# A change to a kernel

A Trainium2 kernel in raw Bass. Each change is traced through the code before it is run; then its result is given, and at the end why.

## The inputs

From the reference program:

~~~python
kernel_name = 'mk_conv_seq_d4_conv_nchw16_r4_045031'
~~~

The reference program's inputs, by name, type and shape:

~~~text
x: float32 [16, 16, 32, 32]
L0_conv_pn_g: float32 [1024]
L0_conv_pn_b: float32 [1024]
L0_conv_Wqk_p: float32 [1024, 2048]
L0_conv_Wv_p: float32 [1024, 1024]
L0_conv_conv_p_w: float32 [128, 1, 3, 3]
L0_conv_conv_p_b: float32 [128]
L0_conv_Wout_p: float32 [1024, 1024]
L0_conv_pln_g: float32 [1024]
L0_conv_pln_b: float32 [1024]
L0_conv_Wqk_w: float32 [1024, 2048]
L0_conv_wn_g: float32 [16384]
L0_conv_wn_b: float32 [16384]
L0_conv_Wv_w: float32 [16384, 1024]
L0_conv_conv_w_w: float32 [128, 1, 3, 3]
L0_conv_conv_w_b: float32 [128]
L0_conv_Wout_w: float32 [1024, 16384]
L1_conv_w1: float32 [16, 16, 3, 3]
L1_conv_b1: float32 [16]
L1_conv_w2: float32 [16, 16, 3, 3]
L1_conv_b2: float32 [16]
L2_conv_w1: float32 [16, 16, 3, 3]
L2_conv_b1: float32 [16]
L2_conv_w2: float32 [16, 16, 3, 3]
L2_conv_b2: float32 [16]
L3_conv_alpha_param: float32 []
L3_conv_beta_param: float32 []
~~~

## The kernel

This version passes the check below. Parts that the changes do not touch are left out, as marked.

~~~python
from contextlib import ExitStack
import concourse.bass as bass
from concourse import mybir
F32 = mybir.dt.float32
FR = mybir.dt.float32r
ALU = mybir.AluOpType
ACT = mybir.ActivationFunctionType
AX = mybir.AxisListType
P = 128
B, C, S = 16, 16, 32
HEADS = 8
PS = 8
PPW = S // PS
TOK = B * PPW * PPW
PD = PS * PS * C
WD = S * S * C
DH = PD // HEADS
KC = PD // P
TT = TOK // P
NBLK = TT * HEADS
BL = B // TT
G = 4
RG = S // G
WP = S + 2
ROWF = WP * B
ROW = S * B
NSLOT = 4
SLOTF = KC * 1024
PREFIX = ["q", "V0", "V1", "k", "V2", "V3", "V4", "v", "V5", "V6", "V7", "wq", "wk", "o"]
NV = WD // P // KC
NO = WD // 1024
V_FIRST = 8
STEPS = 10
NCH = 4
CC = C // NCH
HALF = ROW // 2
SLOTS = STEPS * NCH
LOOP_FROM = NCH + 3
LOOPS = (SLOTS + 1 - LOOP_FROM) // NCH
LOOP_END = LOOP_FROM + NCH * LOOPS
LN_EPS, D_EPS, DT = 1e-5, 1e-6, 0.01
LN2 = 0.6931471805599453
NCONV = 4
WB = 8
WAVES = S // WB
NPIECE = 4
QUAD = 32
def columns(w, layer):
    return (0 if w == 0 else WB * w - 1 - layer), (S if w == WAVES - 1 else WB * (w + 1) - 1 - layer)
def convs_after(s):
    if s == NO - 1:
        return [(WAVES - 1, layer) for layer in range(NCONV)]
    return [(w, s - G + 1 - G * w) for w in range(WAVES - 1) if 0 <= s - G + 1 - G * w < NCONV]
def halo_rows(eng, copy, shifts, w, layer, source, waits, halo_sem):
    a_, b_ = columns(w, layer)
    src, halo = source
    at = slice(a_ * B, b_ * B)
    cols = lambda part, g0, g1, dw: src[part, g0:g1, a_ + dw:b_ + dw, :].rearrange("p g w b -> p g (w b)")
    for semaphore, count in waits:
        eng.wait_ge(semaphore, count)
    for dw in shifts:
        copy(halo[dw * QUAD:(dw + 1) * QUAD, 1:G, at], cols(slice(P - QUAD, P), 0, G - 1, dw)).then_inc(halo_sem, 1)
    for n, dw in enumerate(shifts):
        eng.wait_ge(halo_sem, (w * NCONV + layer) * 2 * len(shifts) + n + 1)
        copy(halo[dw * QUAD:dw * QUAD + C, 0:G - 1, at], cols(slice(0, C), 1, G, dw)).then_inc(halo_sem, 1)
def pairs_done(w, layer, h):
    return (w * NCONV // 2 + layer // 2) * 2 + h + 1
PARAMS = [("pn_g", KC), ("pn_b", KC), ("pln_g", KC), ("pln_b", KC), ("wn_g", P), ("wn_b", P),
# ... lines 69 to 74 left out
NPARAM = _at
UX = ((1, "SV"), (-1, "-SV"))
UY = ((0, "2DV"), (1, "DV"), (-1, "DV"))
UXY = ((2, "DS"), (1, "2DS"), (-1, "-2DS"), (-2, "-DS"))
UYY = ((0, "6DD"), (1, "4DD"), (-1, "4DD"), (2, "DD"), (-2, "DD"))
UXX = ((0, "-2SS"), (2, "SS"), (-2, "SS"))
MATS = ["SV", "-SV", "DV", "2DV", "SS", "-2SS", "DS", "2DS", "-2DS", "-DS", "DD", "4DD", "6DD"]
NF = (S - 2) * B
EDGE_BANK = (3, 4, 0, 1)
NVM = 2 * len(MATS) * P
def build(nc, x_patch, x_window, x_conv, params, wqk_p, wv_p, wout_p, wqk_w, wv_w, wout_w,
          conv_band, conv_halo, vmats, edge, out):
    with ExitStack() as ctx:
        def sb(name, cols):
            return ctx.enter_context(nc.sbuf_tensor(name, [P, cols], F32))
        def sem(name):
            return ctx.enter_context(nc.semaphore(name))
        with ExitStack() as shared:
            vmr = shared.enter_context(nc.sbuf_tensor("vmr", [P, NVM], FR))
            u_parts = shared.enter_context(nc.sbuf_tensor("u_parts", [P, 2 * NCH * ROWF], FR))
        ring = sb("ring", NSLOT * SLOTF)
        prm = sb("prm", NPARAM)
        ones = sb("ones", P)
        xw = sb("xw", P * B + B)
        xa = sb("xa", G * ROWF)
        reg_a = sb("reg_a", 2048)
        reg_b = sb("reg_b", 2048)
        reg_c = sb("reg_c", 2048)
        reg_d = sb("reg_d", G * ROWF)
        reg_e = sb("reg_e", 2048)
        reg_f = sb("reg_f", 2048)
        reg_g = sb("reg_g", 2048)
        small = sb("small", 896)
        bank = ctx.enter_context(nc.psum_tensor("bank", [P, 8, 512], F32))
        def par(name):
            a, b = COL[name]
            return prm[:, a:b]
        ident = par("ident")
        pick = par("mask")
        slot = [ring[:, r * SLOTF:(r + 1) * SLOTF].rearrange("p (k n) -> p k n", k=KC) for r in range(NSLOT)]
        fl = reg_a[:, :].rearrange("p (k t) -> p k t", k=KC)
        prob = reg_a[:, :].rearrange("p (i k) -> p i k", i=NBLK)
        sq = reg_b[:, :].rearrange("p (k t) -> p k t", k=KC)
# ... lines 118 to 123 left out
        wsq = reg_g[:, :].rearrange("p (k b) -> p k b", b=B)
        pf_t = reg_g[:, :].rearrange("p (i t) -> p i t", i=NBLK)
        xwk = xw[:, 0:P * B].rearrange("p (k b) -> p k b", b=B)
# ... lines 127 to 129 left out
        def sm(cols):
            at[0] += cols
            return small[:, at[0] - cols:at[0]]
        rstd_p, patch_part, patch_part2 = (reg_c[:, n * TOK:(n + 1) * TOK] for n in range(1, 4))
        wsum, wsq_sum, wrstd, pl_sum, pl_sq_sum, pl_rstd = (sm(B) for _ in range(6))
        pl = sm(KC * B)
        pl_sq = reg_f[:, 0:KC * B]
        pln = sm(KC * 2 * B)
        negmax, psum_exp, pinv = sm(NBLK), sm(NBLK), sm(NBLK)
        logit, lmax, wexp, wwt, omd, fct, line, ds, nds = (sm(2) for _ in range(9))
        eps_ln = sm(1)
# ... lines 141 to 143 left out
        ld_patch, ld_prm, ld_win, ld_img = sem("ld_patch"), sem("ld_prm"), sem("ld_win"), sem("ld_img")
        ld_slot = [sem(f"ld_slot{r}") for r in range(NSLOT)]
        ld_band, ld_vm = sem("ld_band"), sem("ld_vm")
        pe = {n: sem("pe_" + n) for n in (
            "slot_used", "patch_mean", "patch_var", "win_mean", "pool", "win_var", "pl_mean", "pl_var", "qkv",
            "scores", "vt", "pt", "attn", "out", "ds", "conv", "fld1", "fld2", "edge", "chunk")}
        ve = {n: sem("ve_" + n) for n in (
            "order", "consts", "patch_part", "patch_centred", "fl", "win_sums", "win_centred", "win_sq_sums", "xw", "pl_sums",
            "pl_sq_sums", "pln", "negmax", "prob", "pf", "dsl", "stage", "conv", "bank_turn", "img",
            "clip1", "clip2", "num", "slope", "outer", "cross", "kh", "diff", "clipd", "u", "scales", "fin", "halo", "u_in")}
        ac = {n: sem("ac_" + n) for n in (
            "order", "patch_sq", "patch_std", "fl", "win_sq", "win_std", "pl_std", "qkv", "vt", "exp", "pt", "rows",
            "wwk", "wv", "conv", "p2", "sqr", "lnw", "psq", "w15", "lnd", "inv", "low_end", "ends", "x3", "pad", "hi", "halo", "u_in")}
        po = {n: sem("po_" + n) for n in ("zero", "stat", "bandz", "pick", "vm", "padz", "lo", "cxy", "m", "absum", "hn")}
        ld_last, st_out = [sem(f"ld_last{n}") for n in range(NPIECE)], sem("st_out")
        block = ctx.enter_context(nc.Block())
        stat = reg_e
        STATF = KC * B + B
        stat_v = [reg_e[:, 1024 + m * STATF:1024 + (m + 1) * STATF] for m in range(4)]
        CB = (RG + 2) * C
        bands = reg_c[:, 0:3 * NCONV * CB].rearrange("p (m n) -> p m n", n=CB)
        hmats = xw[:, 0:2 * NCONV * P].rearrange("p (m n) -> p m n", n=P)
        halo_of = {0: reg_e[:, :].rearrange("p (g n) -> p g n", g=G), 1: reg_f[:, :].rearrange("p (g n) -> p g n", g=G)}
        def halo_source(layer):
            return (xa4, halo_of[0]) if layer % 2 == 0 else (xb4, halo_of[1])
        def halo_waits(w, layer):
            if layer == 0:
                return [(ve["stage"], G * (w + 1)), (po["zero"], 4)]
            before = ve if layer % 2 == 0 else ac
            return [(before["conv"], pairs_done(w, layer - 1, 1))]
        la = [NVM + 2 * NCH * ROWF]
        def arena(cols):
            la[0] += cols
            return ring[:, la[0] - cols:la[0]]
# ... lines 178 to 186 left out
        vm = ring[:, la[0]:la[0] + NVM]
        fld = dual(5 * NF)
        p2, cxy, mxy, slope = dual(NF), dual(NF), dual(NF), dual(NF)
# ... lines 190 to 196 left out
        def bank_set(q):
            return 5 - 5 * q
        def fields_in(q, n, m=1):
            return bank[:, bank_set(q) + n:bank_set(q) + n + m, 0:NF]
        def mat(name, first):
            n = MATS.index(name) + (0 if first else len(MATS))
            return vmr[:, n * P:(n + 1) * P]
        def slot_ready(eng, k):
            eng.wait_ge(ld_slot[k % NSLOT], 16 * (k // NSLOT + 1))
        k0 = len(PREFIX)
        k1 = k0 + NV - V_FIRST
        U_PREFIX = V_FIRST + 2
        U_V = U_PREFIX + NV - V_FIRST
        U_ALL = U_V + NO
        released, n_v = [], 0
        for kind in PREFIX:
            if kind in ("q", "k", "v"):
                released.append((pe["qkv"], 4 * (("q", "k", "v").index(kind) + 1)))
            elif kind == "o":
                released.append((pe["out"], 4))
            else:
                n_v += 1
                released.append((pe["slot_used"], n_v))
        @block.sync
        def _(sp):
            sp.dma_start(reg_a[:, :], x_patch).then_inc(ld_patch, 16)
            sp.dma_start(xw[:, 0:P * B], x_window).then_inc(ld_win, 16)
            vslot = 0
            for k, kind in enumerate(PREFIX + ["V"] * NSLOT):
                if k >= NSLOT:
                    sp.wait_ge(*released[k - NSLOT])
                if kind in ("q", "k"):
                    n0 = 0 if kind == "q" else PD
                    src = wqk_p.rearrange("(p k) n -> p k n", k=KC)[:, :, n0:n0 + PD]
                elif kind == "v":
                    src = wv_p.rearrange("(p k) n -> p k n", k=KC)
                elif kind == "o":
                    src = wout_p.rearrange("(h d) n -> d h n", d=DH)
                elif kind in ("wq", "wk"):
                    src = wqk_w[("wq", "wk").index(kind)].rearrange("p (k n) -> p k n", k=KC)
                else:
                    src = wv_w[vslot].rearrange("p (k n) -> p k n", k=KC)
                    vslot += 1
                sp.dma_start(slot[k % NSLOT], src).then_inc(ld_slot[k % NSLOT], 16)
            with sp.Fori(1, (NV - V_FIRST) // NSLOT) as i:
                for m in range(NSLOT):
                    sp.wait_ge(pe["slot_used"], i * NSLOT + (U_PREFIX + m - NSLOT + 1))
                    r = (k0 + m) % NSLOT
                    sp.dma_start(ring[:, r * SLOTF:(r + 1) * SLOTF], wv_w[i * NSLOT + (V_FIRST + m)]).then_inc(ld_slot[r], 16)
            with sp.Fori(0, NO // NSLOT - 1) as i:
                for m in range(NSLOT):
                    sp.wait_ge(pe["slot_used"], i * NSLOT + (U_V + m - NSLOT + 1))
                    r = (k1 + m) % NSLOT
                    sp.dma_start(ring[:, r * SLOTF:(r + 1) * SLOTF], wout_w[i * NSLOT + m]).then_inc(ld_slot[r], 16)
            for s_ in range(NO - NSLOT, NO):
                sp.wait_ge(pe["slot_used"], U_V + s_ - NSLOT + 1)
                r = (k1 + s_) % NSLOT
                if s_ < NO - 1:
                    sp.dma_start(ring[:, r * SLOTF:(r + 1) * SLOTF], wout_w[s_]).then_inc(ld_slot[r], 16)
            for n in range(NPIECE):
                sp.dma_start(ring[:, r * SLOTF + n * SLOTF // NPIECE:r * SLOTF + (n + 1) * SLOTF // NPIECE],
                             wout_w[NO - 1, :, n * SLOTF // NPIECE:(n + 1) * SLOTF // NPIECE]).then_inc(ld_last[n], 16)
            sp.wait_ge(pe["slot_used"], U_ALL)
            sp.dma_start(vm, vmats).then_inc(ld_vm, 16)
            sp.dma_start(edge_m, edge).then_inc(ld_vm, 16)
            for x in range(NCH):
                sp.wait_ge(ve["fin"], x + 1)
                sp.dma_start(out[x * P:(x + 1) * P, :], x3[:, x, :]).then_inc(st_out, 16)
            sp.wait_ge(st_out, 16 * NCH)
        @block.tensor
        def _(te):
            def used(ins):
                ins.then_inc(pe["slot_used"], 1)
            def all_sum(dst, src, ready, value, signal):
                te.wait_ge(ready, value)
                te.matmul(dst, ones[:, :], src, start=True, stop=True).then_inc(pe[signal], 1)
            def project_t(k, first, between=None):
                slot_ready(te, k)
                for h in range(HEADS):
                    if h == HEADS // 2 and between:
                        between()
                    n = first + h // 2
                    if h % 2 == 0 and n >= 2:
                        te.wait_ge(ac["qkv"], n - 1)
                    for c in range(KC):
                        if first == 0 and h == 0:
                            te.wait_ge(ac["fl"], c + 1)
                        ins = te.matmul(bank[:, 4 + n % 2, (h % 2) * TOK:(h % 2 + 1) * TOK],
                                        slot[k % NSLOT][:, c, h * DH:(h + 1) * DH], fl[:, c, :],
                                        start=(c == 0), stop=(c == KC - 1))
                    if h % 2 == 1:
                        ins.then_inc(pe["qkv"], 1)
            def thin(k, lhs, b_, n0, start, stop, pieces=False):
                for c in range(KC):
                    if pieces and c % (KC // NPIECE) == 0:
                        te.wait_ge(ld_last[c // (KC // NPIECE)], 16)
                    for j in range(4):
                        ins = te.matmul(bank[32 * j:32 * j + 32, b_, n0:n0 + 256], lhs(c),
                                        slot[k % NSLOT][:, c, 256 * j:256 * j + 256],
                                        start=start and c == 0, stop=stop and c == KC - 1, skip_group_check=True)
                return ins
            def v_slot(s):
                k = PREFIX.index(f"V{s}")
                slot_ready(te, k)
                used(thin(k, lambda c: xw[:, (s * KC + c) * B:(s * KC + c) * B + 2 * B], 7, 0, s == 0, False))
            te.wait_ge(ve["consts"], 1)
            te.wait_ge(ld_prm, 16)
            all_sum(bank[:, 0, 0:TOK], patch_part, ve["patch_part"], 1, "patch_mean")
            all_sum(bank[:, 2, 0:B], wsum, ve["win_sums"], 1, "win_mean")
            te.wait_ge(ve["win_sums"], 2)
            te.matmul(bank[:, 3, :], par("pool"), reg_g[:, 0:512], start=True, stop=True).then_inc(pe["pool"], 1)
            all_sum(bank[:, 1, 0:TOK], patch_part2, ve["patch_part"], 2, "patch_var")
            def window_sums():
                te.wait_ge(ve["patch_centred"], 1)
                all_sum(bank[:, 0, 0:B], wsq_sum, ve["win_sq_sums"], 1, "win_var")
                all_sum(bank[:, 1, 0:B], pl_sum, ve["pl_sums"], 1, "pl_mean")
            project_t(PREFIX.index("q"), 0, window_sums)
            te.wait_ge(ve["xw"], 1)
            v_slot(0)
            v_slot(1)
            all_sum(bank[:, 2, 0:B], pl_sq_sum, ve["pl_sq_sums"], 1, "pl_var")
            project_t(PREFIX.index("k"), 4)
            for n in range(2, 5):
                v_slot(n)
# ... lines 321 to 326 left out
                    ins = te.matmul(bank[:, 4 + n % 2, :], fl[:, c, t * P:(t + 1) * P],
                                    slot[kv % NSLOT][:, c, half * 512:(half + 1) * 512], start=(c == 0), stop=(c == KC - 1))
                ins.then_inc(pe["qkv"], 1)
            te.wait_ge(ac["pl_std"], 1)
            te.wait_ge(ve["pln"], 1)
            te.wait_ge(ac["qkv"], 8)
            for i in range(NBLK):
                t, h = i // HEADS, i % HEADS
# ... lines 335 to 358 left out
            for i in range(NBLK):
# ... lines 360 to 363 left out
                                prob_t[:, i, :], start=True, stop=True, skip_group_check=True)
                if i % 4 == 3:
                    ins.then_inc(pe["attn"], 1)
            for k, n0 in ((PREFIX.index("wq"), 0), (PREFIX.index("wk"), 256)):
                slot_ready(te, k)
                used(thin(k, lambda c: pln[:, c * 2 * B:(c + 1) * 2 * B], 6, n0, True, True))
            ko = PREFIX.index("o")
            slot_ready(te, ko)
            te.wait_ge(ve["pf"], 4)
# ... lines 373 to 380 left out
            te.wait_ge(ve["dsl"], 2)
            te.matmul(bank[:, 3, 0:64], reg_b[:, 0:P], ident.rearrange("p (g b) -> p g b", g=G)[:, :, 0:B],
                      start=True, stop=True).then_inc(pe["ds"], 1)
            with te.Fori(0, (NV - V_FIRST) // NSLOT) as i:
                for m in range(NSLOT):
                    te.wait_ge(ld_slot[(k0 + m) % NSLOT], i * 16 + 16 * ((k0 + m) // NSLOT + 1))
                    te.wait_ge(po["stat"], i * NSLOT + (m + 1))
                    used(thin(k0 + m, lambda c: stat_v[m][:, c * B:(c + 2) * B], 7, 0, False, False))
            def conv(w, layer):
                a_, b_ = columns(w, layer)
                src, halo = halo_source(layer)
                out_ = lambda g: bank[:, g, 0:(b_ - a_) * B]
                for g in range(G):
                    if layer % 2:
                        te.wait_ge(ac["conv"], pairs_done(w, layer - 1, g // 2))
                    elif layer:
                        te.wait_ge(ve["conv"], pairs_done(w, layer - 1, g // 2))
                    elif w:
                        te.wait_ge(ve["conv"], pairs_done(w - 1, NCONV - 1, g // 2))
                    for dw in range(3):
                        te.matmul(out_(g), bands[:, layer * 3 + dw, C:C + P],
                                  src[:, g, a_ + dw:b_ + dw, :], start=(dw == 0), stop=False)
                te.wait_ge(ac["halo"], 2 * (w * NCONV + layer + 1))
                te.wait_ge(ve["halo"], 4 * (w * NCONV + layer + 1))
                for g in range(G):
                    te.matmul(out_(g), hmats[0:6 * C, layer + (NCONV if g == G - 1 else 0), :], halo[0:6 * C, g, a_ * B:b_ * B],
                              start=False, stop=True).then_inc(pe["conv"], 1)
            def chunk_rows(x, g, half):
                w0 = half * S // 2
                return te.matmul(bank[QUAD * g:QUAD * (g + 1), 4 + x, (1 - half) * HALF:(2 - half) * HALF],
                                 pick[:, x * QUAD:(x + 1) * QUAD],
                                 xa4[:, g, 1 + w0:1 + w0 + S // 2, :], start=True, stop=True, skip_group_check=True)
# ... lines 413 to 440 left out
            def stencil(dst, part, first, terms, high):
                p3 = part.rearrange("p (w b) -> p w b", b=B)
                for n, (off, m) in enumerate(terms):
                    last = te.matmul(dst[:, 0:NF], mat(m, first), p3[:, 2 + off:S + off, :],
                                     start=(high and n == 0), stop=(not high and n == len(terms) - 1))
                return last
# ... lines 447 to 481 left out
        def _(v):
            n_order = [0]
            def then(ins):
                n_order[0] += 1
                ins.then_inc(ve["order"], 1)
                v.wait_ge(ve["order"], n_order[0])
            def kb(row, k):
                return row.unsqueeze(1).to_broadcast([P, k, row.shape[1]])
            then(v.memset(ones[:, :], 1.0))
            then(v.memset(eps_ln, LN_EPS))
            then(v.memset(xw[:, P * B:], 0.0))
            v.memset(pln, 0.0).then_inc(ve["consts"], 1)
            v.wait_ge(ve["consts"], 1)
            v.wait_ge(ld_patch, 16)
            v.tensor_reduce(patch_part, fl.rearrange("p k t -> p t k"), AX.X, ALU.add).then_inc(ve["patch_part"], 1)
            v.wait_ge(ld_win, 16)
            v.tensor_reduce(wsum, xwk.rearrange("p k b -> p b k"), AX.X, ALU.add).then_inc(ve["win_sums"], 1)
            v.wait_ge(pe["patch_mean"], 1)
            mean = reg_c[:, 0:TOK]
            then(v.tensor_scalar(mean, bank[:, 0, 0:TOK], 1.0 / PD, None, ALU.mult))
            v.tensor_tensor(fl, fl, kb(mean, KC), ALU.subtract).then_inc(ve["patch_centred"], 1)
            for w2 in range(2):
                ins = v.tensor_reduce(reg_g[:, w2 * 256:(w2 + 1) * 256],
                                      xw[:, w2 * 1024:(w2 + 1) * 1024].rearrange("p (w n) -> p n w", w=4), AX.X, ALU.add)
                if w2 == 0:
                    then(ins)
            ins.then_inc(ve["win_sums"], 1)
            v.wait_ge(ac["patch_sq"], 1)
            v.tensor_reduce(patch_part2, sq.rearrange("p k t -> p t k"), AX.X, ALU.add).then_inc(ve["patch_part"], 1)
            v.wait_ge(ac["patch_std"], 1)
            v.wait_ge(ld_prm, 16)
            v.wait_ge(ve["patch_centred"], 1)
            then(v.reciprocal(rstd_p, rstd_p))
            for c in range(KC):
                v.scalar_tensor_tensor(fl[:, c, :], fl[:, c, :], par("pn_g")[:, c:c + 1], rstd_p,
                                       ALU.mult, ALU.mult).then_inc(ve["fl"], 1)
            v.wait_ge(pe["win_mean"], 1)
            v.wait_ge(ve["win_sums"], 2)
            then(v.tensor_scalar(wsum, bank[:, 2, 0:B], 1.0 / WD, None, ALU.mult))
            v.wait_ge(pe["pool"], 1)
            v.tensor_tensor(xwk, xwk, kb(wsum, P), ALU.subtract).then_inc(ve["win_centred"], 1)
            for q in range(4):
                then(v.tensor_copy(pl[32 * q:32 * q + 32, :], bank[32 * q:32 * q + 32, 3, q * P:(q + 1) * P]))
            pl3 = pl.rearrange("p (k b) -> p k b", b=B)
            plq3 = pl_sq.rearrange("p (k b) -> p k b", b=B)
            v.tensor_reduce(pl_sum, pl3.rearrange("p k b -> p b k"), AX.X, ALU.add).then_inc(ve["pl_sums"], 1)
            v.wait_ge(ac["win_sq"], 1)
            v.tensor_reduce(wsq_sum, wsq.rearrange("p k b -> p b k"), AX.X, ALU.add).then_inc(ve["win_sq_sums"], 1)
            v.wait_ge(pe["pl_mean"], 1)
            then(v.tensor_scalar(pl_sum, bank[:, 1, 0:B], 1.0 / PD, None, ALU.mult))
            then(v.tensor_tensor(pl3, pl3, kb(pl_sum, KC), ALU.subtract))
            then(v.tensor_tensor(pl_sq, pl, pl, ALU.mult))
            v.tensor_reduce(pl_sq_sum, plq3.rearrange("p k b -> p b k"), AX.X, ALU.add).then_inc(ve["pl_sq_sums"], 1)
            v.wait_ge(ac["win_std"], 1)
            v.wait_ge(ve["win_centred"], 1)
            then(v.reciprocal(wrstd, wrstd))
            then(v.tensor_tensor(xwk, xwk, kb(wrstd, P), ALU.mult))
            then(v.tensor_tensor(xwk, xwk, par("wn_g").unsqueeze(2).to_broadcast([P, P, B]), ALU.mult))
            v.tensor_tensor(xwk, xwk, par("wn_b").unsqueeze(2).to_broadcast([P, P, B]), ALU.add).then_inc(ve["xw"], 1)
            v.wait_ge(ac["pl_std"], 1)
            then(v.reciprocal(pl_rstd, pl_rstd))
            then(v.tensor_tensor(pl3, pl3, kb(pl_rstd, KC), ALU.mult))
            then(v.tensor_tensor(pl3, pl3, par("pln_g").unsqueeze(2).to_broadcast([P, KC, B]), ALU.mult))
            v.tensor_tensor(pln.rearrange("p (k b) -> p k b", b=2 * B)[:, :, 0:B], pl3,
                            par("pln_b").unsqueeze(2).to_broadcast([P, KC, B]), ALU.add).then_inc(ve["pln"], 1)
            for n in range(4):
                v.wait_ge(pe["scores"], n + 1)
                if n == 0:
# ... lines 550 to 587 left out
                v.wait_ge(pe["attn"], n + 1)
                v.tensor_tensor(pf_t[:, 4 * n:4 * n + 4, :], pf_t[:, 4 * n:4 * n + 4, :],
                                bank[:, n, :].rearrange("p (i k) -> p i k", k=P), ALU.add).then_inc(ve["pf"], 1)
            v.wait_ge(pe["slot_used"], U_PREFIX)
            v.wait_ge(ac["wwk"], 1)
            qk = reg_b[:, 256:512]
            then(v.tensor_tensor(qk, bank[:, 6, 0:256], reg_b[:, 0:256], ALU.mult))
# ... lines 595 to 638 left out
            def conv(w, layer):
                a_, b_ = columns(w, layer)
                for h in range(2):
                    v.wait_ge(pe["conv"], (w * NCONV + layer) * G + 2 * h + 2)
                    xv = xa4[:, 2 * h:2 * h + 2, 1 + a_:1 + b_, :]
                    v.scalar_tensor_tensor(
                        xv, bank[:, 2 * h:2 * h + 2, 0:(b_ - a_) * B].rearrange("p g (w b) -> p g w b", b=B),
                        par("conv_b")[:, layer:layer + 1], xv, ALU.add, ALU.add).then_inc(ve["conv"], 1)
# ... lines 647 to 659 left out
            def f(par_, n, m=1):
                return fld[par_][:, n * NF:(n + m) * NF]
# ... lines 662 to 728 left out
        def _(a):
            a.dma_start(prm[:, :], params).then_inc(ld_prm, 16)
            nc.scalar.preload_act_table_set("sqrt_and_others")
            a.wait_ge(ve["consts"], 1)
            a.wait_ge(ve["patch_centred"], 1)
            a.activation(reg_b[:, :], reg_a[:, :], ACT.Square).then_inc(ac["patch_sq"], 1)
            a.wait_ge(pe["patch_var"], 1)
            a.activation(rstd_p, bank[:, 1, 0:TOK], ACT.Sqrt, bias=eps_ln, scale=1.0 / PD).then_inc(ac["patch_std"], 1)
            a.wait_ge(ld_prm, 16)
            for c in range(KC):
                a.wait_ge(ve["fl"], c + 1)
                a.activation(fl[:, c, :], fl[:, c, :], ACT.Identity, bias=par("pn_b")[:, c:c + 1]).then_inc(ac["fl"], 1)
            a.wait_ge(ve["win_centred"], 1)
            a.activation(reg_g[:, :], xw[:, 0:P * B], ACT.Square).then_inc(ac["win_sq"], 1)
            for n in range(4):
                if n == 2:
                    a.wait_ge(pe["win_var"], 1)
                    a.activation(wrstd, bank[:, 0, 0:B], ACT.Sqrt, bias=eps_ln, scale=1.0 / WD).then_inc(ac["win_std"], 1)
                a.wait_ge(pe["qkv"], n + 1)
                a.activation(reg_c[:, n * 512:(n + 1) * 512], bank[:, 4 + n % 2, :], ACT.Copy).then_inc(ac["qkv"], 1)
            a.wait_ge(po["zero"], 1)
            a.dma_start(xa4[:, :, 1:S + 1, :], x_conv.rearrange("p (g w b) -> p g w b", g=G, b=B)).then_inc(ld_img, 16)
            for n in range(4):
                a.wait_ge(pe["qkv"], 4 + n + 1)
                a.activation(reg_d[:, n * 512:(n + 1) * 512], bank[:, 4 + n % 2, :], ACT.Copy).then_inc(ac["qkv"], 1)
            a.wait_ge(pe["pl_var"], 1)
            a.activation(pl_rstd, bank[:, 2, 0:B], ACT.Sqrt, bias=eps_ln, scale=1.0 / PD).then_inc(ac["pl_std"], 1)
            for n in range(4):
                a.wait_ge(pe["qkv"], 8 + n + 1)
                a.activation(reg_e[:, n * 512:(n + 1) * 512], bank[:, 4 + n % 2, :], ACT.Copy).then_inc(ac["qkv"], 1)
# ... lines 759 to 765 left out
            for n in range(4):
                a.wait_ge(pe["pt"], n + 1)
                a.activation(reg_b[:, n * 512:(n + 1) * 512], bank[:, 4 + n % 2, :], ACT.Copy).then_inc(ac["pt"], 1)
            a.wait_ge(pe["slot_used"], U_PREFIX)
            a.activation(reg_b[:, 0:256], bank[:, 6, 256:512], ACT.Copy).then_inc(ac["wwk"], 1)
            a.wait_ge(ve["dsl"], 1)
            a.activation(wexp, logit, ACT.Exp).then_inc(ac["wwk"], 1)
# ... lines 773 to 795 left out
            def u_there(c):
                a.wait_ge(ac["u_in"], NCH + c // 2 + 1)
                if c % 2:
                    a.wait_ge(ve["u_in"], c // 2 + 1)
            def pad(k, c):
                a.wait_ge(ve["u"], k)
                a.activation(u3(c)[:, 1:S + 1:S - 1, :], u3(c)[:, 2:S:S - 3, :], ACT.Copy).then_inc(ac["pad"], 1)
            def high(k, c, later):
                if not later:
                    u_there(c)
                    a.activation(u_hi[c], u[c], ACT.Copy).then_inc(ac["hi"], 1)
                    return
                pad(k - NCH, c)
                a.wait_ge(ac["pad"], k - NCH)
                a.wait_ge(pe["fld2"], k - NCH)
                a.activation(u_hi[c][:, B:(S + 1) * B], u_in(c), ACT.Copy).then_inc(ac["hi"], 1)
# ... lines 812 to 859 left out
        def _(p):
            p.memset(xa[:, :], 0.0).then_inc(po["zero"], 1)
            p.wait_ge(pe["scores"], 4)
            p.memset(reg_d[:, :], 0.0).then_inc(po["zero"], 1)
            p.wait_ge(pe["attn"], 4)
            p.wait_ge(ve["xw"], 1)
            for m in range(NSLOT):
                n = V_FIRST + m
                p.tensor_copy(stat_v[m], xw[:, n * KC * B:n * KC * B + STATF]).then_inc(po["stat"], 1)
            with p.Fori(1, (NV - V_FIRST) // NSLOT) as i:
                for m in range(NSLOT):
                    p.wait_ge(pe["slot_used"], i * NSLOT + (U_PREFIX + m - NSLOT + 1))
                    p.tensor_copy(stat_v[m], xw[:, bass.ds(i * (NSLOT * KC * B) + (V_FIRST + m) * KC * B, STATF)])\
                        .then_inc(po["stat"], 1)
            p.wait_ge(ve["img"], TT)
            p.memset(bands, 0.0).then_inc(po["bandz"], 1)
            p.wait_ge(po["bandz"], 1)
            for r in range(RG):
# ... lines 878 to 896 left out
            p.tensor_copy(vmr[:, :], vm).then_inc(po["vm"], 1)
            def low(k, c, later=True):
                p.wait_ge(ac["hi"], k)
                at = slice(B, (S + 1) * B) if later else slice(0, ROWF)
                p.tensor_tensor(u_lo[c][:, at], u[c][:, at], u_hi[c][:, at].bitcast(F32),
                                ALU.subtract).then_inc(po["lo"], 1)
# ... lines 903 to 908 left out
                    p.tensor_tensor(abs_[n], ab[n][:, 0:NF], ab[n][:, NF:2 * NF], ALU.add).then_inc(po["absum"], 1)
                    p.wait_ge(po["absum"], k - 1)
                    p.tensor_tensor(num[n][:, NF:2 * NF], abs_[n], cxy[n], ALU.add).then_inc(po["hn"], 1)
# ... lines 912 to 915 left out
                    p.tensor_tensor(cxy[q], fld[q][:, 0:NF], fld[q][:, NF:2 * NF], ALU.mult).then_inc(po["cxy"], 1)
# ... lines 917 to 927 left out
def vertical_operators(np):
    sv = np.eye(S) * 2 + np.eye(S, k=1) + np.eye(S, k=-1)
    dv = np.eye(S, k=1) - np.eye(S, k=-1)
    edge = np.eye(S)
    edge[0], edge[S - 1] = edge[1], edge[S - 2]
    ops = {"SV": sv / 8, "DV": dv / 8, "SS": sv @ sv / 64, "DS": dv @ sv / 64, "DD": dv @ dv / 64}
    def op(name):
        factor = name[:-2]
        return {"": 1, "-": -1}.get(factor) or int(factor), ops[name[-2:]]
    four = lambda m: np.kron(m.T, np.eye(CC))
    mats = [four(op(n)[0] * op(n)[1]) for n in MATS] + [four(op(n)[0] * op(n)[1] @ edge) for n in MATS]
    return (np.concatenate(mats, 1).astype(np.float32), four(edge).astype(np.float32))
def kernel(**inputs):
# ... lines 941 to 964 left out
    cols = {
# ... lines 966 to 971 left out
        "conv_b": np.tile(conv_b.T, (RG, 1)),
# ... lines 973 to 982 left out
    for n in ("x_patch", "x_window", "x_conv", "params", "wqk_p", "wv_p", "wout_p", "wqk_w", "wv_w", "wout_w",
# ... lines 984 to 986 left out
        args.append(nc.dram_tensor(n, arrays[n].shape, F32, kind="ExternalInput").ap())
    args.append(nc.dram_tensor("out", (NCH * P, ROW), F32, kind="ExternalOutput").ap())
# ... lines 989 to 993 left out
~~~

## The check

Each version is built for the chip and then run in the instruction-level simulator with its race detector on. The run must end, and the outputs must be finite and agree with the reference within bounds. A version can fail by a data race, a semaphore race, a deadlock, NaN or inf, wrong values, a read of memory that it has not written, or a refusal by the build. The simulator fills memory that was never written with NaN and refuses most reads of bytes that still belong to an earlier tile. The race detector takes semaphore waits and drains, with what follows from them, as order. Queue order serves between TensorE's matmuls and transposes, except in the row-tile case below; on another engine it does not order a compute instruction's write after an earlier compute instruction's read, whatever the distance. It also counts as data races, when nothing orders them, two engines on one PSUM bank and 32-partition quadrant, reads included; two matmuls from different row tiles of one tiling mode into one bank and quadrant; and two Pool instructions in which different Q7 cores both read or both write the same 16 partitions, the cores being counted from each operand's start partition. A wait on an engine's compute instruction covers its earlier compute instructions. Most reads of SBUF or PSUM bytes last written under another tensor's name are refused, padding included.

## Change 1, to the kernel above

~~~diff
--- before.py
+++ after.py
@@ -26,10 +26,10 @@
 ROW = S * B
 NSLOT = 4
 SLOTF = KC * 1024
-PREFIX = ["q", "V0", "V1", "k", "V2", "V3", "V4", "v", "V5", "V6", "V7", "wq", "wk", "o"]
+PREFIX = ["wq", "q", "wk", "V0", "V1", "k", "V2", "V3", "V4", "v", "V5", "V6", "V7", "V8", "V9", "V10", "o",
+          "V11", "V12", "V13", "V14", "V15"]
 NV = WD // P // KC
 NO = WD // 1024
-V_FIRST = 8
 STEPS = 10
 NCH = 4
 CC = C // NCH
@@ -130,7 +130,7 @@
         def sm(cols):
             at[0] += cols
             return small[:, at[0] - cols:at[0]]
-        rstd_p, patch_part, patch_part2 = (reg_c[:, n * TOK:(n + 1) * TOK] for n in range(1, 4))
+        rstd_p = reg_c[:, TOK:2 * TOK]
         wsum, wsq_sum, wrstd, pl_sum, pl_sq_sum, pl_rstd = (sm(B) for _ in range(6))
         pl = sm(KC * B)
         pl_sq = reg_f[:, 0:KC * B]
@@ -148,18 +148,15 @@
             "slot_used", "patch_mean", "patch_var", "win_mean", "pool", "win_var", "pl_mean", "pl_var", "qkv",
             "scores", "vt", "pt", "attn", "out", "ds", "conv", "fld1", "fld2", "edge", "chunk")}
         ve = {n: sem("ve_" + n) for n in (
-            "order", "consts", "patch_part", "patch_centred", "fl", "win_sums", "win_centred", "win_sq_sums", "xw", "pl_sums",
+            "order", "consts", "patch_centred", "fl", "pool_sums", "win_sums", "win_centred", "win_sq_sums", "xw", "pl_sums",
             "pl_sq_sums", "pln", "negmax", "prob", "pf", "dsl", "stage", "conv", "bank_turn", "img",
             "clip1", "clip2", "num", "slope", "outer", "cross", "kh", "diff", "clipd", "u", "scales", "fin", "halo", "u_in")}
         ac = {n: sem("ac_" + n) for n in (
             "order", "patch_sq", "patch_std", "fl", "win_sq", "win_std", "pl_std", "qkv", "vt", "exp", "pt", "rows",
             "wwk", "wv", "conv", "p2", "sqr", "lnw", "psq", "w15", "lnd", "inv", "low_end", "ends", "x3", "pad", "hi", "halo", "u_in")}
-        po = {n: sem("po_" + n) for n in ("zero", "stat", "bandz", "pick", "vm", "padz", "lo", "cxy", "m", "absum", "hn")}
+        po = {n: sem("po_" + n) for n in ("zero", "bandz", "pick", "vm", "padz", "lo", "cxy", "m", "absum", "hn")}
         ld_last, st_out = [sem(f"ld_last{n}") for n in range(NPIECE)], sem("st_out")
         block = ctx.enter_context(nc.Block())
-        stat = reg_e
-        STATF = KC * B + B
-        stat_v = [reg_e[:, 1024 + m * STATF:1024 + (m + 1) * STATF] for m in range(4)]
         CB = (RG + 2) * C
         bands = reg_c[:, 0:3 * NCONV * CB].rearrange("p (m n) -> p m n", n=CB)
         hmats = xw[:, 0:2 * NCONV * P].rearrange("p (m n) -> p m n", n=P)
@@ -203,26 +200,24 @@
             return vmr[:, n * P:(n + 1) * P]
         def slot_ready(eng, k):
             eng.wait_ge(ld_slot[k % NSLOT], 16 * (k // NSLOT + 1))
-        k0 = len(PREFIX)
-        k1 = k0 + NV - V_FIRST
-        U_PREFIX = V_FIRST + 2
-        U_V = U_PREFIX + NV - V_FIRST
+        k1 = len(PREFIX)
+        U_W = 2
+        U_V = U_W + NV
         U_ALL = U_V + NO
-        released, n_v = [], 0
+        released, n_thin = [], 0
         for kind in PREFIX:
             if kind in ("q", "k", "v"):
                 released.append((pe["qkv"], 4 * (("q", "k", "v").index(kind) + 1)))
             elif kind == "o":
                 released.append((pe["out"], 4))
             else:
-                n_v += 1
-                released.append((pe["slot_used"], n_v))
+                n_thin += 1
+                released.append((pe["slot_used"], n_thin))
         @block.sync
         def _(sp):
             sp.dma_start(reg_a[:, :], x_patch).then_inc(ld_patch, 16)
             sp.dma_start(xw[:, 0:P * B], x_window).then_inc(ld_win, 16)
-            vslot = 0
-            for k, kind in enumerate(PREFIX + ["V"] * NSLOT):
+            for k, kind in enumerate(PREFIX):
                 if k >= NSLOT:
                     sp.wait_ge(*released[k - NSLOT])
                 if kind in ("q", "k"):
@@ -235,14 +230,8 @@
                 elif kind in ("wq", "wk"):
                     src = wqk_w[("wq", "wk").index(kind)].rearrange("p (k n) -> p k n", k=KC)
                 else:
-                    src = wv_w[vslot].rearrange("p (k n) -> p k n", k=KC)
-                    vslot += 1
+                    src = wv_w[int(kind[1:])].rearrange("p (k n) -> p k n", k=KC)
                 sp.dma_start(slot[k % NSLOT], src).then_inc(ld_slot[k % NSLOT], 16)
-            with sp.Fori(1, (NV - V_FIRST) // NSLOT) as i:
-                for m in range(NSLOT):
-                    sp.wait_ge(pe["slot_used"], i * NSLOT + (U_PREFIX + m - NSLOT + 1))
-                    r = (k0 + m) % NSLOT
-                    sp.dma_start(ring[:, r * SLOTF:(r + 1) * SLOTF], wv_w[i * NSLOT + (V_FIRST + m)]).then_inc(ld_slot[r], 16)
             with sp.Fori(0, NO // NSLOT - 1) as i:
                 for m in range(NSLOT):
                     sp.wait_ge(pe["slot_used"], i * NSLOT + (U_V + m - NSLOT + 1))
@@ -270,11 +259,11 @@
             def all_sum(dst, src, ready, value, signal):
                 te.wait_ge(ready, value)
                 te.matmul(dst, ones[:, :], src, start=True, stop=True).then_inc(pe[signal], 1)
-            def project_t(k, first, between=None):
+            def project_t(k, first, between={}):
                 slot_ready(te, k)
                 for h in range(HEADS):
-                    if h == HEADS // 2 and between:
-                        between()
+                    if h in between:
+                        between[h]()
                     n = first + h // 2
                     if h % 2 == 0 and n >= 2:
                         te.wait_ge(ac["qkv"], n - 1)
@@ -300,21 +289,33 @@
                 slot_ready(te, k)
                 used(thin(k, lambda c: xw[:, (s * KC + c) * B:(s * KC + c) * B + 2 * B], 7, 0, s == 0, False))
             te.wait_ge(ve["consts"], 1)
+            te.wait_ge(ld_patch, 16)
+            for c in range(KC):
+                ins = te.matmul(bank[:, 0, 0:TOK], ones[:, :], fl[:, c, :], start=(c == 0), stop=(c == KC - 1))
+            ins.then_inc(pe["patch_mean"], 1)
             te.wait_ge(ld_prm, 16)
-            all_sum(bank[:, 0, 0:TOK], patch_part, ve["patch_part"], 1, "patch_mean")
-            all_sum(bank[:, 2, 0:B], wsum, ve["win_sums"], 1, "win_mean")
-            te.wait_ge(ve["win_sums"], 2)
+            te.wait_ge(ve["pool_sums"], 1)
             te.matmul(bank[:, 3, :], par("pool"), reg_g[:, 0:512], start=True, stop=True).then_inc(pe["pool"], 1)
-            all_sum(bank[:, 1, 0:TOK], patch_part2, ve["patch_part"], 2, "patch_var")
-            def window_sums():
-                te.wait_ge(ve["patch_centred"], 1)
-                all_sum(bank[:, 0, 0:B], wsq_sum, ve["win_sq_sums"], 1, "win_var")
-                all_sum(bank[:, 1, 0:B], pl_sum, ve["pl_sums"], 1, "pl_mean")
-            project_t(PREFIX.index("q"), 0, window_sums)
+            for c in range(KC):
+                te.wait_ge(ac["patch_sq"], c // (KC // 2) + 1)
+                ins = te.matmul(bank[:, 1, 0:TOK], ones[:, :], sq[:, c, :], start=(c == 0), stop=(c == KC - 1))
+            ins.then_inc(pe["patch_var"], 1)
+            all_sum(bank[:, 2, 0:B], pl_sum, ve["pl_sums"], 1, "pl_mean")
+            def first_sums():
+                all_sum(bank[:, 1, 0:B], pl_sq_sum, ve["pl_sq_sums"], 1, "pl_var")
+                all_sum(bank[:, 0, 0:B], wsum, ve["win_sums"], 1, "win_mean")
+            def w_slot(kind):
+                k = PREFIX.index(kind)
+                slot_ready(te, k)
+                te.wait_ge(ve["pln"], 1)
+                used(thin(k, lambda c: pln[:, c * 2 * B:(c + 1) * 2 * B], 6, 256 * ("wq", "wk").index(kind), True, True))
+            def last_sum():
+                all_sum(bank[:, 2, 0:B], wsq_sum, ve["win_sq_sums"], 1, "win_var")
+            project_t(PREFIX.index("q"), 0, {2: first_sums, 4: lambda: w_slot("wq"), 6: last_sum})
+            w_slot("wk")
             te.wait_ge(ve["xw"], 1)
             v_slot(0)
             v_slot(1)
-            all_sum(bank[:, 2, 0:B], pl_sq_sum, ve["pl_sq_sums"], 1, "pl_var")
             project_t(PREFIX.index("k"), 4)
             for n in range(2, 5):
                 v_slot(n)
@@ -327,8 +328,6 @@
                     ins = te.matmul(bank[:, 4 + n % 2, :], fl[:, c, t * P:(t + 1) * P],
                                     slot[kv % NSLOT][:, c, half * 512:(half + 1) * 512], start=(c == 0), stop=(c == KC - 1))
                 ins.then_inc(pe["qkv"], 1)
-            te.wait_ge(ac["pl_std"], 1)
-            te.wait_ge(ve["pln"], 1)
             te.wait_ge(ac["qkv"], 8)
             for i in range(NBLK):
                 t, h = i // HEADS, i % HEADS
@@ -364,9 +363,8 @@
                                 prob_t[:, i, :], start=True, stop=True, skip_group_check=True)
                 if i % 4 == 3:
                     ins.then_inc(pe["attn"], 1)
-            for k, n0 in ((PREFIX.index("wq"), 0), (PREFIX.index("wk"), 256)):
-                slot_ready(te, k)
-                used(thin(k, lambda c: pln[:, c * 2 * B:(c + 1) * 2 * B], 6, n0, True, True))
+            for n in range(8, 11):
+                v_slot(n)
             ko = PREFIX.index("o")
             slot_ready(te, ko)
             te.wait_ge(ve["pf"], 4)
@@ -381,11 +379,8 @@
             te.wait_ge(ve["dsl"], 2)
             te.matmul(bank[:, 3, 0:64], reg_b[:, 0:P], ident.rearrange("p (g b) -> p g b", g=G)[:, :, 0:B],
                       start=True, stop=True).then_inc(pe["ds"], 1)
-            with te.Fori(0, (NV - V_FIRST) // NSLOT) as i:
-                for m in range(NSLOT):
-                    te.wait_ge(ld_slot[(k0 + m) % NSLOT], i * 16 + 16 * ((k0 + m) // NSLOT + 1))
-                    te.wait_ge(po["stat"], i * NSLOT + (m + 1))
-                    used(thin(k0 + m, lambda c: stat_v[m][:, c * B:(c + 2) * B], 7, 0, False, False))
+            for n in range(11, NV):
+                v_slot(n)
             def conv(w, layer):
                 a_, b_ = columns(w, layer)
                 src, halo = halo_source(layer)
@@ -492,58 +487,55 @@
             then(v.memset(xw[:, P * B:], 0.0))
             v.memset(pln, 0.0).then_inc(ve["consts"], 1)
             v.wait_ge(ve["consts"], 1)
-            v.wait_ge(ld_patch, 16)
-            v.tensor_reduce(patch_part, fl.rearrange("p k t -> p t k"), AX.X, ALU.add).then_inc(ve["patch_part"], 1)
             v.wait_ge(ld_win, 16)
-            v.tensor_reduce(wsum, xwk.rearrange("p k b -> p b k"), AX.X, ALU.add).then_inc(ve["win_sums"], 1)
-            v.wait_ge(pe["patch_mean"], 1)
-            mean = reg_c[:, 0:TOK]
-            then(v.tensor_scalar(mean, bank[:, 0, 0:TOK], 1.0 / PD, None, ALU.mult))
-            v.tensor_tensor(fl, fl, kb(mean, KC), ALU.subtract).then_inc(ve["patch_centred"], 1)
             for w2 in range(2):
                 ins = v.tensor_reduce(reg_g[:, w2 * 256:(w2 + 1) * 256],
                                       xw[:, w2 * 1024:(w2 + 1) * 1024].rearrange("p (w n) -> p n w", w=4), AX.X, ALU.add)
                 if w2 == 0:
                     then(ins)
-            ins.then_inc(ve["win_sums"], 1)
-            v.wait_ge(ac["patch_sq"], 1)
-            v.tensor_reduce(patch_part2, sq.rearrange("p k t -> p t k"), AX.X, ALU.add).then_inc(ve["patch_part"], 1)
-            v.wait_ge(ac["patch_std"], 1)
-            v.wait_ge(ld_prm, 16)
-            v.wait_ge(ve["patch_centred"], 1)
-            then(v.reciprocal(rstd_p, rstd_p))
-            for c in range(KC):
-                v.scalar_tensor_tensor(fl[:, c, :], fl[:, c, :], par("pn_g")[:, c:c + 1], rstd_p,
-                                       ALU.mult, ALU.mult).then_inc(ve["fl"], 1)
-            v.wait_ge(pe["win_mean"], 1)
-            v.wait_ge(ve["win_sums"], 2)
-            then(v.tensor_scalar(wsum, bank[:, 2, 0:B], 1.0 / WD, None, ALU.mult))
+            ins.then_inc(ve["pool_sums"], 1)
+            v.wait_ge(pe["patch_mean"], 1)
+            mean = reg_c[:, 0:TOK]
+            then(v.tensor_scalar(mean, bank[:, 0, 0:TOK], 1.0 / PD, None, ALU.mult))
+            for h in range(2):
+                part = fl[:, h * KC // 2:(h + 1) * KC // 2, :]
+                v.tensor_tensor(part, part, kb(mean, KC // 2), ALU.subtract).then_inc(ve["patch_centred"], 1)
             v.wait_ge(pe["pool"], 1)
-            v.tensor_tensor(xwk, xwk, kb(wsum, P), ALU.subtract).then_inc(ve["win_centred"], 1)
             for q in range(4):
                 then(v.tensor_copy(pl[32 * q:32 * q + 32, :], bank[32 * q:32 * q + 32, 3, q * P:(q + 1) * P]))
             pl3 = pl.rearrange("p (k b) -> p k b", b=B)
             plq3 = pl_sq.rearrange("p (k b) -> p k b", b=B)
             v.tensor_reduce(pl_sum, pl3.rearrange("p k b -> p b k"), AX.X, ALU.add).then_inc(ve["pl_sums"], 1)
-            v.wait_ge(ac["win_sq"], 1)
-            v.tensor_reduce(wsq_sum, wsq.rearrange("p k b -> p b k"), AX.X, ALU.add).then_inc(ve["win_sq_sums"], 1)
+            v.wait_ge(ac["patch_std"], 1)
+            v.wait_ge(ld_prm, 16)
+            v.wait_ge(ve["patch_centred"], 2)
+            then(v.reciprocal(rstd_p, rstd_p))
+            for c in range(KC):
+                v.scalar_tensor_tensor(fl[:, c, :], fl[:, c, :], par("pn_g")[:, c:c + 1], rstd_p,
+                                       ALU.mult, ALU.mult).then_inc(ve["fl"], 1)
             v.wait_ge(pe["pl_mean"], 1)
-            then(v.tensor_scalar(pl_sum, bank[:, 1, 0:B], 1.0 / PD, None, ALU.mult))
+            then(v.tensor_scalar(pl_sum, bank[:, 2, 0:B], 1.0 / PD, None, ALU.mult))
             then(v.tensor_tensor(pl3, pl3, kb(pl_sum, KC), ALU.subtract))
             then(v.tensor_tensor(pl_sq, pl, pl, ALU.mult))
             v.tensor_reduce(pl_sq_sum, plq3.rearrange("p k b -> p b k"), AX.X, ALU.add).then_inc(ve["pl_sq_sums"], 1)
+            v.tensor_reduce(wsum, xwk.rearrange("p k b -> p b k"), AX.X, ALU.add).then_inc(ve["win_sums"], 1)
+            v.wait_ge(ac["pl_std"], 1)
+            then(v.reciprocal(pl_rstd, pl_rstd))
+            then(v.tensor_tensor(pl3, pl3, kb(pl_rstd, KC), ALU.mult))
+            then(v.tensor_tensor(pl3, pl3, par("pln_g").unsqueeze(2).to_broadcast([P, KC, B]), ALU.mult))
+            v.tensor_tensor(pln.rearrange("p (k b) -> p k b", b=2 * B)[:, :, 0:B], pl3,
+                            par("pln_b").unsqueeze(2).to_broadcast([P, KC, B]), ALU.add).then_inc(ve["pln"], 1)
+            v.wait_ge(pe["win_mean"], 1)
+            then(v.tensor_scalar(wsum, bank[:, 0, 0:B], 1.0 / WD, None, ALU.mult))
+            v.tensor_tensor(xwk, xwk, kb(wsum, P), ALU.subtract).then_inc(ve["win_centred"], 1)
+            v.wait_ge(ac["win_sq"], 1)
+            v.tensor_reduce(wsq_sum, wsq.rearrange("p k b -> p b k"), AX.X, ALU.add).then_inc(ve["win_sq_sums"], 1)
             v.wait_ge(ac["win_std"], 1)
             v.wait_ge(ve["win_centred"], 1)
             then(v.reciprocal(wrstd, wrstd))
             then(v.tensor_tensor(xwk, xwk, kb(wrstd, P), ALU.mult))
             then(v.tensor_tensor(xwk, xwk, par("wn_g").unsqueeze(2).to_broadcast([P, P, B]), ALU.mult))
             v.tensor_tensor(xwk, xwk, par("wn_b").unsqueeze(2).to_broadcast([P, P, B]), ALU.add).then_inc(ve["xw"], 1)
-            v.wait_ge(ac["pl_std"], 1)
-            then(v.reciprocal(pl_rstd, pl_rstd))
-            then(v.tensor_tensor(pl3, pl3, kb(pl_rstd, KC), ALU.mult))
-            then(v.tensor_tensor(pl3, pl3, par("pln_g").unsqueeze(2).to_broadcast([P, KC, B]), ALU.mult))
-            v.tensor_tensor(pln.rearrange("p (k b) -> p k b", b=2 * B)[:, :, 0:B], pl3,
-                            par("pln_b").unsqueeze(2).to_broadcast([P, KC, B]), ALU.add).then_inc(ve["pln"], 1)
             for n in range(4):
                 v.wait_ge(pe["scores"], n + 1)
                 if n == 0:
@@ -588,7 +580,7 @@
                 v.wait_ge(pe["attn"], n + 1)
                 v.tensor_tensor(pf_t[:, 4 * n:4 * n + 4, :], pf_t[:, 4 * n:4 * n + 4, :],
                                 bank[:, n, :].rearrange("p (i k) -> p i k", k=P), ALU.add).then_inc(ve["pf"], 1)
-            v.wait_ge(pe["slot_used"], U_PREFIX)
+            v.wait_ge(pe["slot_used"], U_W)
             v.wait_ge(ac["wwk"], 1)
             qk = reg_b[:, 256:512]
             then(v.tensor_tensor(qk, bank[:, 6, 0:256], reg_b[:, 0:256], ALU.mult))
@@ -730,20 +722,25 @@
             a.dma_start(prm[:, :], params).then_inc(ld_prm, 16)
             nc.scalar.preload_act_table_set("sqrt_and_others")
             a.wait_ge(ve["consts"], 1)
-            a.wait_ge(ve["patch_centred"], 1)
-            a.activation(reg_b[:, :], reg_a[:, :], ACT.Square).then_inc(ac["patch_sq"], 1)
+            for h in range(2):
+                at_h = slice(h * KC * TOK // 2, (h + 1) * KC * TOK // 2)
+                a.wait_ge(ve["patch_centred"], h + 1)
+                a.activation(reg_b[:, at_h], reg_a[:, at_h], ACT.Square).then_inc(ac["patch_sq"], 1)
             a.wait_ge(pe["patch_var"], 1)
             a.activation(rstd_p, bank[:, 1, 0:TOK], ACT.Sqrt, bias=eps_ln, scale=1.0 / PD).then_inc(ac["patch_std"], 1)
             a.wait_ge(ld_prm, 16)
             for c in range(KC):
                 a.wait_ge(ve["fl"], c + 1)
                 a.activation(fl[:, c, :], fl[:, c, :], ACT.Identity, bias=par("pn_b")[:, c:c + 1]).then_inc(ac["fl"], 1)
-            a.wait_ge(ve["win_centred"], 1)
-            a.activation(reg_g[:, :], xw[:, 0:P * B], ACT.Square).then_inc(ac["win_sq"], 1)
             for n in range(4):
-                if n == 2:
+                if n == 1:
+                    a.wait_ge(pe["pl_var"], 1)
+                    a.activation(pl_rstd, bank[:, 1, 0:B], ACT.Sqrt, bias=eps_ln, scale=1.0 / PD).then_inc(ac["pl_std"], 1)
+                    a.wait_ge(ve["win_centred"], 1)
+                    a.activation(reg_g[:, :], xw[:, 0:P * B], ACT.Square).then_inc(ac["win_sq"], 1)
+                if n == 3:
                     a.wait_ge(pe["win_var"], 1)
-                    a.activation(wrstd, bank[:, 0, 0:B], ACT.Sqrt, bias=eps_ln, scale=1.0 / WD).then_inc(ac["win_std"], 1)
+                    a.activation(wrstd, bank[:, 2, 0:B], ACT.Sqrt, bias=eps_ln, scale=1.0 / WD).then_inc(ac["win_std"], 1)
                 a.wait_ge(pe["qkv"], n + 1)
                 a.activation(reg_c[:, n * 512:(n + 1) * 512], bank[:, 4 + n % 2, :], ACT.Copy).then_inc(ac["qkv"], 1)
             a.wait_ge(po["zero"], 1)
@@ -751,8 +748,6 @@
             for n in range(4):
                 a.wait_ge(pe["qkv"], 4 + n + 1)
                 a.activation(reg_d[:, n * 512:(n + 1) * 512], bank[:, 4 + n % 2, :], ACT.Copy).then_inc(ac["qkv"], 1)
-            a.wait_ge(pe["pl_var"], 1)
-            a.activation(pl_rstd, bank[:, 2, 0:B], ACT.Sqrt, bias=eps_ln, scale=1.0 / PD).then_inc(ac["pl_std"], 1)
             for n in range(4):
                 a.wait_ge(pe["qkv"], 8 + n + 1)
                 a.activation(reg_e[:, n * 512:(n + 1) * 512], bank[:, 4 + n % 2, :], ACT.Copy).then_inc(ac["qkv"], 1)
@@ -766,7 +761,7 @@
             for n in range(4):
                 a.wait_ge(pe["pt"], n + 1)
                 a.activation(reg_b[:, n * 512:(n + 1) * 512], bank[:, 4 + n % 2, :], ACT.Copy).then_inc(ac["pt"], 1)
-            a.wait_ge(pe["slot_used"], U_PREFIX)
+            a.wait_ge(pe["slot_used"], U_W)
             a.activation(reg_b[:, 0:256], bank[:, 6, 256:512], ACT.Copy).then_inc(ac["wwk"], 1)
             a.wait_ge(ve["dsl"], 1)
             a.activation(wexp, logit, ACT.Exp).then_inc(ac["wwk"], 1)
@@ -861,16 +856,6 @@
             p.memset(xa[:, :], 0.0).then_inc(po["zero"], 1)
             p.wait_ge(pe["scores"], 4)
             p.memset(reg_d[:, :], 0.0).then_inc(po["zero"], 1)
-            p.wait_ge(pe["attn"], 4)
-            p.wait_ge(ve["xw"], 1)
-            for m in range(NSLOT):
-                n = V_FIRST + m
-                p.tensor_copy(stat_v[m], xw[:, n * KC * B:n * KC * B + STATF]).then_inc(po["stat"], 1)
-            with p.Fori(1, (NV - V_FIRST) // NSLOT) as i:
-                for m in range(NSLOT):
-                    p.wait_ge(pe["slot_used"], i * NSLOT + (U_PREFIX + m - NSLOT + 1))
-                    p.tensor_copy(stat_v[m], xw[:, bass.ds(i * (NSLOT * KC * B) + (V_FIRST + m) * KC * B, STATF)])\
-                        .then_inc(po["stat"], 1)
             p.wait_ge(ve["img"], TT)
             p.memset(bands, 0.0).then_inc(po["bandz"], 1)
             p.wait_ge(po["bandz"], 1)
~~~

### Trace

1. The diff, in order.
 - `PREFIX` becomes 22 entries, with `wq`/`wk` at the front and V8 to V15 added; `V_FIRST` is gone.
 - `rstd_p` stays at reg_c[256:512]; `patch_part` and `patch_part2` go.
 - Semaphores: `patch_part` goes, `pool_sums` comes, `po["stat"]` goes, and the `stat_v` views of reg_e go.
 - `k1`, `U_W`, `U_V` and `released` are redefined.
 - SP: the V loop is removed.
 - TensorE: patch sums use `fl` and `sq` directly (banks 0, 1). `pl_mean` goes to bank 2, `pl_var` to bank 1, `win_mean` to bank 0, `win_var` to bank 2. wq/wk go to bank 6 during and after q. V8 to V10 run after attention, V11 to V15 after `ds`.
 - VectorE: reordered statistics; `slot_used` wait is now `U_W`.
 - ScalarE: squares in two halves, `pl_std` and `win_sq` at n == 1, `win_std` at n == 3; the bank 6 copy waits for `U_W`.
 - Pool: stationary copies go, with waits on `pe["attn"]` 4, `ve["xw"]` 1 and `slot_used` 11 to 14.

2. Ring numbers. The entries are wq0 q1 wk2 V0 3 V1 4 k5 V2 6 V3 7 V4 8 v9 V5 10 V6 11 V7 12 V8 13 V9 14 V10 15 o16 V11 17 to V15 21, so `k1` = 22, equal to the former 14+8. Thin counts are wq 1, wk 2, V0 3, V7 10, V8 11, V10 13, V11 14, V15 18. k=4 waits for `slot_used` 1 (wq), k=5 for `qkv` 4, k=17 for 11 (V8), k=20 for `out` 4. The first wout load waits for 18+0-4+1 = 15, which is V12, k=18, slot 2 = 22 % 4. `U_V` is 18 as before. Each reload follows its reader, and TensorE consumed the previous load first, so two loads never share a `ld_slot` in flight.

3. Does the opening statistics chain deadlock? TensorE needs `consts` and `ld_patch`, then gives `patch_mean`. VectorE issues `pool_sums` first, then takes `patch_mean` and gives `patch_centred` 1, 2. ScalarE squares halves of 1024 columns, `patch_sq` 1, 2. TensorE does pool, then `patch_var`, with `c // 4 + 1` giving 1 for c 0 to 3 and 2 for 4 to 7. VectorE takes `pool`, gives `pl_sums`, and waits for `patch_std`. No cycle.

4. The q projection. h=0,1 need `ac["fl"]`. At h=2, `pl_sq_sums` and `win_sums` need only `pe["pl_mean"]`, already issued. At h=4, `w_slot("wq")` needs `pln`, which needs `pl_std`; ScalarE gives it after the n=0 copy (`qkv` 1) and `pl_var`. `win_centred` needs `win_mean` from h=2. At h=6, `win_sq_sums` needs `win_sq`, available. ScalarE at n=3 needs `win_var`, issued at h=6. `ve["xw"]` follows. It all proceeds.

5. PSUM banks. Bank 1 is read by ScalarE for `rstd_p`; its rewrite at h=2 waits for `pl_sq_sums`, which VectorE issues after `ac["patch_std"]`. Bank 0's mean read precedes `win_sums`. Bank 2's `pl_sum` read precedes `win_sq_sums`. Scores start after `ac["qkv"]` 8 and `ve["xw"]`, which cover `pl_std`, `win_std` and the VectorE reads. No conflict there.

6. SBUF in the statistics. `sq` in reg_b is read by TensorE and covered by `patch_var`. reg_g: the pool matmul precedes `win_centred` through `v.wait_ge(pe["pool"], 1)`, so the ScalarE square is safe. `wsum` is overwritten after `pe["win_mean"]`. `rstd_p` is overwritten by the n=0 copy, after all `fl` increments. The mean is written under `then`.

7. V8 to V15 now read xw directly. For s=15, c=7 the columns are 2032:2064, exactly the width 2064, and the padding was set before `consts`. `hmats` covers xw[:, 0:1024], while V8 starts at 1024, so the late slots do not touch it. Its writer is left out.

8. Pool lost its waits. `p.wait_ge(ve["img"], TT)` remains before the `bands` memset. The image code is left out; whether it carries order from `pe["out"]` cannot be read here.

9. Bank 6 is now filled early, while q runs. The wk group's start clears bits, not data, so wq's finished result survives: the Trainium skill's PSUM page says `first_mm` clears `has_written` bits only. Whether a left-out line uses bank 6 in between is unseen.

10. What did the old wait `a.wait_ge(pe["slot_used"], U_PREFIX)` protect besides bank 6? The old wk thin matmuls, count 10, were issued after the attention loop, so the wait also meant that attention was complete. The instruction behind it is `a.activation(reg_b[:, 0:256], bank[:, 6, 256:512], ACT.Copy)`. Just before, ScalarE copied the transposed probabilities: `a.activation(reg_b[:, n * 512:(n + 1) * 512], bank[:, 4 + n % 2, :], ACT.Copy).then_inc(ac["pt"], 1)`. TensorE's attention loop reads `prob_t[:, i, :]`. The definition of `prob_t` is left out, but reg_b is the only place the printed code puts the `pt` result, and `prob` itself is reg_a. With 128 columns per block, blocks 0 and 1 are reg_b[:, 0:256].

11. With the new wait `U_W` = 2, the count was reached when `w_slot("wk")` finished, before V0. ScalarE's queue is now: wait `pt` 4, copy reg_b[:, 1536:2048], wait `slot_used` 2 (long met), overwrite reg_b[:, 0:256]. Does `pe["pt"]` 4 cover the attention reads? The attention loop over all 16 blocks comes after the left-out section that must hold the transposes, and its last operand line with `pe["attn"]` is printed. The transposes therefore precede it, and `pt` 4 says nothing about attention matmuls. Could TensorE be ahead anyway? The blocks 0 and 1 may well finish early in time, but no semaphore orders them before the write. ScalarE waits for no `pe["attn"]` between the two copies, all lines there being printed.

12. VectorE's matching wait is harmless: it comes after `v.wait_ge(pe["attn"], n + 1)` up to 4, so its write of reg_b[:, 256:512] follows attention. Only the ScalarE write is exposed.

13. Ranking. The unordered pair is TensorE's read of reg_b[:, 0:256] as attention operand against ScalarE's write of the same bytes. It exists on every schedule, and the race detector judges by order, not by luck. Damaged values could follow, but the race is met first. The residual doubt is the unseen `prob_t` definition and the left-out transposes. The forecast is a data race.

Verdict before the run: it fails with a data race (chance of passing: 5 in 100).

### Result

The version failed with a data race.

~~~text
RaceCondition: Single-core race (core 0)
READ(reg_b) without proper synchronization with prior op WRITE(reg_b) which is Activation instruction #53, but this READ is only synchronized with Activation instructions through #50.
Prior Instruction I-3192 : ACT Activation wait:S[pe_slot_used]>=2 out=[dt.float32@reg_b_set:[[2048, 128], [1, 256]]] in=[dt.float32@bank_set+3328:[[4096, 128], [1, 256]], 0, 1, 0] func=ActivationFunctionType.Copy  update:S[ac_wwk]++1
Current Instruction I-774 :  PE Matmult wait:S[ac_pt]>=1 out=[dt.float32@bank_set:[[4096, 128], [1, 128]]] in=[dt.float32@reg_b_set:[[2048, 128], [1, 128]], dt.float32@reg_e_set:[[2048, 128], [1, 128]]] start_tensor_calc=True stop_tensor_calc=True tile_size=(128, 128) tile_position=(0, 0) 
~~~

## Trying a fix

Steps 10, 11 and 13 found this. I-3192 is ScalarE's bank 6 copy, Activation #53, waiting only for `pe_slot_used` 2; I-774 is the attention matmul reading reg_b, ordered only through #50. ScalarE's copy must wait for `pe["attn"]` 4, the order that count 10 carried.

~~~diff
--- before.py
+++ after.py
@@ -763,4 +763,5 @@
                 a.activation(reg_b[:, n * 512:(n + 1) * 512], bank[:, 4 + n % 2, :], ACT.Copy).then_inc(ac["pt"], 1)
             a.wait_ge(pe["slot_used"], U_W)
+            a.wait_ge(pe["attn"], 4)
             a.activation(reg_b[:, 0:256], bank[:, 6, 256:512], ACT.Copy).then_inc(ac["wwk"], 1)
             a.wait_ge(ve["dsl"], 1)
~~~

All sixteen attention matmuls complete before the copy, so their reads of reg_b are ordered before its write. The attention loop needs only ScalarE work queued earlier, as in the passing kernel, so no cycle is expected. The remaining risk is a second fault behind this one: the waits that Pool lost, or a left-out writer of xw or reg_e that leaned on the removed stationary copies. Chance of passing: 77 in 100.

The patched version passed the check.

The patch passes the check and cures the fault; it was not run on a chip. The copy can no longer overlap attention, while the early wq and wk matmuls stay. A lower count might do, which rests on the left-out `prob_t`. The cause's "waiting only for" is too narrow: `a.wait_ge(pe["pt"], n + 1)` reaches 4 before it. That attention needs only earlier ScalarE work is partly a guess at left-out lines. No other printed place needs mending.

## Why change 1 failed

The rule comes from the race detector's terms and the code: a write on another engine must wait for the last read of the bytes it replaces. Before the change, the wk matmuls, issued after the attention loop, gave the awaited count and so protected these lines.

A chip is exposed too: the Trainium skill's architecture page says engines run in parallel and synchronize only through semaphores. Attention could then multiply wk projections in place of probabilities (not run).

The trace in hindsight. The forecast of a data race was right and reached the real cause; steps 10 and 11 decided it and hold. Step 10 rested on left-out lines for `prob_t`; the message settles that attention reads `reg_b` from its start. Step 11 left the timing open with "may well finish early in time"; the message lists the write as the prior operation. Steps 8 and 9 left open the order behind `ve["img"]` and other uses of bank 6; the patched version adds one wait before the `reg_b` copy and passes, so neither fails the check.

To carry over. When producers of a shared counting semaphore are moved earlier, list for each consumer every buffer that the old count protected besides the one it names, and check that the new count, or another wait, still orders the consumer after the last access to that buffer that it must follow.
